# A change to a kernel

A Trainium2 kernel in raw Bass for eight cores. Each change is traced through the code before it is run; then its result is given, and at the end why.

## The inputs

From the reference program:

~~~python
kernel_name = 'mk_seq_postln_d1_jaxref_1024_54949a'
def setup_inputs(seed: int = 0):
    np.random.seed(seed)
    _w = jnp.asarray
    def _L0_attn_setup():
        import jax, jax.numpy as jnp
        import numpy as np
        DT = 1.0
        N_HEAD = 16
        key = jax.random.key(seed)
        ks = jax.random.split(key, 10)
        B, T, D = (2, 2048, 1024)
        s = 1.0 / np.sqrt(D)
        return {'x': jax.random.normal(ks[0], (B, T, D), dtype=jnp.float32), 'Wq': jax.random.uniform(ks[1], (D, D), jnp.float32, -s, s), 'bq': jnp.zeros((D,), jnp.float32), 'Wk': jax.random.uniform(ks[2], (D, D), jnp.float32, -s, s), 'bk': jnp.zeros((D,), jnp.float32), 'Wv': jax.random.uniform(ks[3], (D, D), jnp.float32, -s, s), 'bv': jnp.zeros((D,), jnp.float32), 'Wo': jax.random.uniform(ks[4], (D, D), jnp.float32, -s, s), 'bo': jnp.zeros((D,), jnp.float32), 'alpha': jnp.float32(0.01)}
    _L0_attn_in = _L0_attn_setup()
    def _L0_ffn_setup():
        import jax, jax.numpy as jnp
        import numpy as np
        BLOCK = 16
        _GRID = jnp.array([0.0, 0.5, 1.0, 1.5, 2.0, 3.0, 4.0, 6.0], dtype=jnp.float32)
        _MID = jnp.array([0.25, 0.75, 1.25, 1.75, 2.5, 3.5, 5.0], dtype=jnp.float32)
        def fp4_quant_dequant(x):
            shape = x.shape
            xb = x.reshape(shape[:-1] + (shape[-1] // BLOCK, BLOCK))
            scale = jnp.max(jnp.abs(xb), axis=-1, keepdims=True) / 6.0
            scale = jnp.maximum(scale, jnp.float32(1e-12))
            xn = xb / scale
            idx = jnp.searchsorted(_MID, jnp.abs(xn))
            q = _GRID[idx] * jnp.sign(xn) * scale
            return q.reshape(shape)
        def fp4_linear(x, w):
            xq = fp4_quant_dequant(x)
            wq = fp4_quant_dequant(w)
            return jnp.einsum('bsk,nk->bsn', xq, wq)
        key = jax.random.key(seed)
        k1, k2, k3, k4 = jax.random.split(key, 4)
        H, I = (1024, 2816)
        x = jax.random.normal(k1, (4, 4096, H), dtype=jnp.float32)
        w_gate = jax.random.normal(k2, (I, H), dtype=jnp.float32) * 0.02
        w_up = jax.random.normal(k3, (I, H), dtype=jnp.float32) * 0.02
        w_down = jax.random.normal(k4, (H, I), dtype=jnp.float32) * 0.02
        return {'x': x, 'w_gate': w_gate, 'w_up': w_up, 'w_down': w_down}
    _L0_ffn_in = _L0_ffn_setup()
    _d = {
        "L0_attn_x": _L0_attn_in["x"],
        "L0_attn_Wq": _L0_attn_in["Wq"],
        "L0_attn_bq": _L0_attn_in["bq"],
        "L0_attn_Wk": _L0_attn_in["Wk"],
        "L0_attn_bk": _L0_attn_in["bk"],
        "L0_attn_Wv": _L0_attn_in["Wv"],
        "L0_attn_bv": _L0_attn_in["bv"],
        "L0_attn_Wo": _L0_attn_in["Wo"],
        "L0_attn_bo": _L0_attn_in["bo"],
        "L0_attn_alpha": _L0_attn_in["alpha"],
        "L0_ffn_w_gate": _L0_ffn_in["w_gate"],
        "L0_ffn_w_up": _L0_ffn_in["w_up"],
        "L0_ffn_w_down": _L0_ffn_in["w_down"],
    }
    _x0 = _d["L0_attn_x"]
    _d["L0_attn_x"] = jax.random.normal(jax.random.fold_in(jax.random.key(seed), 1), (8, 2048, 1024), dtype=_x0.dtype)
    del _x0
    return _d
~~~

## The kernel

This version passes the check below. Parts that the changes do not touch are left out, as marked.

~~~python
import numpy as np
import concourse.bass as bass
import concourse.mybir as mybir
from concourse.bass_utils import run_bass_kernel_spmd
from contextlib import ExitStack
F32 = mybir.dt.float32
BF16 = mybir.dt.bfloat16
U16 = mybir.dt.uint16
AF = mybir.ActivationFunctionType
ALU = mybir.AluOpType
AX = mybir.AxisListType
T = 2048
D = 1024
NP = 8
NTT = T // 128
NCT = D // 128
QC = 512
NQC = T // QC
I_FF = 2816
HF = I_FF // 2
NIT = I_FF // 128
EPS = 1e-5
S_MUL = 2.0 ** 63 / 6.0
S_MIN = 1e-12 * 2.0 ** 63
X_MUL = (1.0 - 2.0 ** -24) * 2.0 ** -63
Q_MUL = 2.0 ** 63
UNITS = [(hp, qc) for hp in range(NP) for qc in range(NQC)]
NU = len(UNITS)
def unit_steps(qc):
    di = [4 * qc + i for i in range(4)]
    nd = [("N", k) for k in range(NTT) if k not in di]
    return (nd[0:3] + [("F", di[0], di[1])] + nd[3:6] + [("D", di[0], di[1])]
            + nd[6:9] + [("F", di[2], di[3])] + nd[9:12] + [("D", di[2], di[3])])
STEPS = [unit_steps(qc) for _, qc in UNITS]
S_RANK = [j - (j > 7) for j in range(16)]
FIRST_JOBS = []
# ... lines 37 to 41 left out
FIRST_BANK = (4, 5, 0, 1, 2, 3)
def unit_jobs():
    jobs = [[] for _ in range(NU)]
    jobs[0] = [("K", 1, 0), ("K", 1, 1)]
    jobs[1] = [("K", 1, 2), ("Q", 0, 3)]
    jobs[2] = [("K", 1, 3), ("Q", 1, 0)]
    jobs[3] = [("Q", 1, 1)]
    vj = [("V", g, 2 * t) for g in range(1, 4) for t in range(NTT // 2)]
    for u in range(NU - 2):
        if 0 < u < 24:
            n = 2 if u == 3 else 1
# ... lines 53 to 59 left out
JOBS = unit_jobs()
JOB_STEP = [[4 * (i * 4 // len(js)) for i in range(len(js))] for js in JOBS]
PASS_STEP = (0, 0, 0, 1, 1, 1, 2, 2)
ALL_JOBS = FIRST_JOBS + [job for js in JOBS for job in js]
PROJ_NO = {job: i + 1 for i, job in enumerate(ALL_JOBS)}
KV_NO = {job: i + 1 for i, job in enumerate(j for j in ALL_JOBS if j[0] != "Q")}
Q_NO = {job[1:]: i + 1 for i, job in enumerate(j for j in ALL_JOBS if j[0] == "Q")}
PB, DB = 4, 5
NPROJ = len(ALL_JOBS)
def bank_before(job):
    i = PROJ_NO[job] - 1
    if i < 6:
        return None
    if i < len(FIRST_JOBS):
        return ALL_JOBS[i - 6]
    return ALL_JOBS[12] if i == len(FIRST_JOBS) else ALL_JOBS[i - 1]
def v_no(g, kt):
    return KV_NO[("V", g, kt - kt % 2)]
CHUNKS = [(("g", "u")[i], n, 0) for n in range(NIT) for i in range(2)]
CHUNKS += [("d", n, h) for n in range(8) for h in range(2)]
NCH = len(CHUNKS)
Q_COST = (1.22, 0.25, 0.56, 1.23, 0.69, 0.43, 1.23)
def chunk_cols(k):
    return HF if CHUNKS[k][0] == "d" else D
def quant_cost(n, F):
    return Q_COST[n] * (1 if n == 1 else F / 1024.0) + 0.11
def step_cost(u, j):
    c = 0.75 * (j % 4 == 1)
    if j == 0 and u > 0:
        c += 0.75 * (2 if u > 24 else 1)
    if j == 6 and u > 1:
        c += 1.5
    for i, job in enumerate(JOBS[u]):
        if job[0] == "Q":
            c += 0.8 * (3 if 0 < job[2] < 3 else 2) * (j == JOB_STEP[u][i] + 4)
        else:
            c += 0.8 * (j == JOB_STEP[u][i] + 2)
    return c
def quant_plan():
    per, ends, k, n, have = [], [], 0, 0, 0.0
    for g in range(16 * NU):
        have += STEP_US - step_cost(g // 16, g % 16)
        count = 0
        while k < NCH and have > 0.5 * quant_cost(n, chunk_cols(k)):
            have -= quant_cost(n, chunk_cols(k))
            count += 1
# ... lines 106 to 112 left out
STEP_US = 1.43
QUANT_OPS, QUANT_END = quant_plan()
SEG = [(0, 4), (4, 4), (8, 3), (11, 4), (15, 4), (19, 3)]
def chunk_after(u, j):
    return min([k for k in range(NCH) if QUANT_END[k] >= 16 * u + j] or [NCH - 1])
GATE_LOADS = {}
for _c, _at in ((1, (24, 5)), (2, (25, 5)), (3, (26, 5)), (4, (28, 9))):
    GATE_LOADS.setdefault(chunk_after(*_at), []).append(_c)
W_SLOT = [5, 6, 7, 8] + [k % 6 for k in range(NTT - 4)]
W_TURN = [W_SLOT[:t + 1].count(W_SLOT[t]) for t in range(NTT)]
W_ALL = [W_SLOT.count(s) for s in range(9)]
RING = [("X", 1), ("X", 2), ("X", 3)]
# ... lines 125 to 128 left out
RING_NO = {use: i for i, use in enumerate(RING)}
RING_LOADS = {use: sum(i % 3 == n % 3 for i in range(3, n + 1)) for n, use in enumerate(RING)}
def ring_stores(n):
    return sum(i % 3 == n % 3 and RING[i][0] == "D" for i in range(n + 1))
FQ = [("X", 0), ("X", 1)]
for _t in range(NTT):
# ... lines 135 to 137 left out
FQ_AT = {c: 7 * i for i, c in enumerate(FQ)}
class Once:
    def __init__(self, e):
        self.e = e
        self.made = {}
    def wait_ge(self, sem, n):
        if n > self.made.get(sem, 0):
            self.e.wait_ge(sem, n)
            self.made[sem] = n
class Pump:
    def __init__(self):
        self.waiting = []
        self.count = {}
    def add(self, name, steps):
        self.waiting.append((name, steps))
        self.count[name] = 0
    def one(self):
        name, steps = self.waiting[0]
        cost = next(steps)
        self.count[name] += 1
        if self.count[name] == 7:
            self.waiting.pop(0)
        return cost
    def run(self, us):
        while self.waiting and us > 0.5:
            us -= self.one()
    def until(self, name, n):
        while self.count[name] < n:
            self.one()
def build_program():
    nc = bass.Bass("TRN2", target_bir_lowering=False)
    dram = lambda n, s, dt=F32, kind="ExternalInput": nc.dram_tensor(n, s, dt, kind=kind).ap()
    xT_h = dram("xT", [NQC, 128, NCT * QC])
    x_h = dram("x", [T, D])
    wq_h = dram("wq", [NP, 128, NCT * 128])
# ... lines 173 to 187 left out
    wds_d = dram("wd_scr", [8, 128, I_FF], BF16, "Internal")
    den_d = dram("den_scr", [2, 2 * QC], F32, "Internal")
    rec_d = dram("rec_scr", [2, 2 * QC], F32, "Internal")
    wg_r = wg_h.rearrange("(n q) c -> n q c", q=128)
    wu_r = wu_h.rearrange("(n q) c -> n q c", q=128)
# ... lines 193 to 200 left out
    def chunk_dram(k):
        kind, n, h = CHUNKS[k]
        if kind == "g":
            return wg_r[n], wgs_d[n]
        if kind == "u":
            return wu_r[n], wus_d[n]
        return wd_r[n, :, h * HF:(h + 1) * HF], wds_d[n, :, h * HF:(h + 1) * HF]
    es = ExitStack()
    with es:
        sem = lambda n: es.enter_context(nc.semaphore(n))
        sems = lambda n, k: [sem(f"{n}{i}") for i in range(k)]
        s_score = sem("score")
        s_diag = sem("diag")
        s_proj = sem("proj")
        s_av = sem("av")
        s_wo = sem("wo_mm")
        s_gate = sem("gate")
        s_up = sem("up")
        s_down = sem("down")
        s_exp = sem("exp")
        s_q0 = sem("q0")
        s_avc0 = sem("avc0")
        s_xa = sem("xa")
        s_va = sem("va")
        s_tabe = sem("tabe")
        s_x1 = sem("x1")
        s_silu = sem("silu")
        s_acc = sem("acc")
        s_outn = sem("outn")
        s_fin = sem("fin")
        s_set = sem("setup")
        s_one = sem("ones0")
        s_xv = sem("xv")
        s_vv = sem("vv")
        s_kv = sem("kv")
        s_qv = sem("qv")
        s_sd = sem("sd")
        s_avc1 = sem("avc1")
        s_div = sem("div")
        s_wq = sem("wquant")
        s_row = sem("row")
        s_mul = sem("mul")
        s_fq = sem("fquant")
        s_res = sem("res")
        s_last = sem("lastrow")
        s_iota = sem("iota")
        s_ones1 = sem("ones1")
        s_rec = sem("rec")
        s_pn = sem("pnorm")
        s_fn = sem("fnorm")
        d_c = sem("dC")
        d_bv = sem("dBV")
        d_bo = sem("dBO")
        d_x = [sems(f"dX{h}", 4) for h in range(2)]
        d_v0 = sems("dV0", 2)
        d_qk = sems("dQK", 2)
        d_v = sems("dV", 2)
        d_den = sem("dDen")
        d_cd = sem("dCD")
        d_rec = sem("dRec")
        d_bc = sem("dBC")
        d_wl = sems("dWL", 2)
        d_wt = sems("dWT", 2)
        d_ws = sems("dWS", 2)
        d_wo = sem("dWO")
        d_wg = sems("dWG", 6)
        d_wu = sems("dWU", 6)
        d_wd = sems("dWD", 2)
        d_row = sems("dRow", 9)
        d_x1 = sems("dX1S", 9)
        d_ring = sems("dRing", 3)
        d_out = sems("dOut", 3)
        d_xt = sems("dXT", 2)
        d_ht = [sems(f"dHT{h}", 2) for h in range(2)]
        d_fin = sems("dFin", 2)
        BASE = 16384
        KB = 1024
        def sb(name, cols, dt, off):
            size = cols * (4 if dt == F32 else 2)
            assert off % 32 == 0 and BASE + off + size <= 229344, (name, off, size)
            return nc.alloc_sbuf_tensor_at(name, [128, cols], dt, offset=BASE + off).ap()
        O_C = 0
        O_X = 17 * KB
        O_AT = O_X + 32 * KB
        O_R1 = O_AT + 32 * KB
        O_R2 = O_R1 + 44 * KB
        O_EV = O_R2 + 48 * KB
        O_QZ = O_EV + 10 * KB
# ... lines 289 to 306 left out
        sclA = tab[:, 1932:1944]
        xT = sb("xTs", NCT * T, BF16, O_X).rearrange("p (q c t) -> p q c t", q=NQC, t=QC)
        attnT = sb("attnT", NP * T, BF16, O_AT).rearrange("p (c t) -> p c t", t=T)
        wqk = [[sb(f"wqk{s}{w}", NCT * 128, BF16, O_R1 + (2 * s + w) * 2 * KB)
                .rearrange("p (c m) -> p c m", m=128) for w in range(2)] for s in range(2)]
        wvs = [sb(f"wvs{i}", NCT * 256, BF16, O_R1 + (8 + 4 * i) * KB).rearrange(
            "p (c m) -> p c m", m=256) for i in range(2)]
        VW = NTT * 4 * 144
        Vt = [sb("V0", VW, BF16, O_R1 + 16 * KB), sb("V1", VW, BF16, O_R2)]
        VV = [v.rearrange("p (k n d) -> p k n d", n=4, d=144) for v in Vt]
        KT = [sb("KT0", T, BF16, O_R1 + 34 * KB), sb("KT1", T, BF16, O_R2 + 18 * KB)]
        QR = [[sb(f"Q{i}{n}", QC, BF16, o + n * KB) for n in range(4)]
              for i, o in enumerate((O_R2 + 22 * KB, O_R2 + 26 * KB, O_R1 + 38 * KB))]
        PTR = 5
        PT = [sb(f"PT{i}", 2 * QC, BF16, O_R2 + (30 + 2 * i) * KB) for i in range(PTR)]
        SD = [sb(f"SD{i}", 2 * QC, F32, O_R2 + (40 + 4 * i) * KB) for i in range(2)]
        AVs = [[sb(f"AV{h}{i}", QC, F32, O_EV + (4 * i + 2 * h) * KB) for h in range(2)]
               for i in range(2)]
        recD = sb("recD", QC, F32, O_EV + 8 * KB)
        wst = [sb(f"wst{i}", HF, F32, O_QZ + 5632 * i) for i in range(2)]
        wqo = [sb(f"wqo{i}", HF, BF16, O_QZ + 11264 + 2816 * i) for i in range(2)]
        wtr = [sb(f"wtr{i}", HF, BF16, O_QZ + 16896 + 2816 * i) for i in range(2)]
        qr = sb("qr", 88, F32, O_QZ + 22528)
        qs = sb("qs", 88, F32, O_QZ + 22880)
        xst = [sb(f"xst{i}", NCT * QC, F32, o) for i, o in enumerate(
            (O_AT, O_AT + 16 * KB, O_R2, O_R2 + 30 * KB))]
        vst = sb("vst", NCT * 256, F32, O_QZ)
# ... lines 334 to 342 left out
        O_Z = O_R1 + 88 * KB
# ... lines 344 to 350 left out
        HB_WAS = ((), (0,), (0, 1))
        HQ_WAS = ((1, 2), (2,))
        HQT_WAS = ((3, 4), (4,))
        assert O_QZ == O_Z + 14 * KB
        stat2 = sb("stat2", 64, F32, O_C + 3 * KB)
        sg = [sb(f"sg{i}", QC, F32, O_C + 5 * KB + 2 * KB * i) for i in range(2)]
        x1q = [sb(f"x1q{i}", D, BF16, O_C + 9 * KB + 2 * KB * i) for i in range(2)]
        junk = sb("junk", D, BF16, O_C + 13 * KB)
        fr = sb("fr", 88, F32, O_C + 15 * KB)
        fs = sb("fs", 88, F32, O_C + 15 * KB + 384)
        ps = es.enter_context(nc.psum_tensor("ps", [128, 4096], F32)).ap()
# ... lines 362 to 370 left out
        def stripe_of(u, j):
            if STEPS[u][j][0] == "F":
                return 3
            return 1 if STEPS[u][j][1] < 4 * UNITS[u][1] else 2
        blk = lambda a: a.rearrange("p (b k) -> p b k", k=16)
        bcast = lambda a: a.unsqueeze(2).broadcast_to([128, a.shape[1], 16])
        quant_ops = (
            lambda e, x, o, r, s: e.tensor_reduce(
                out=r, in_=blk(x), axis=AX.X, op=ALU.max, apply_absolute_value=True),
            lambda e, x, o, r, s: e.tensor_scalar(
                out=s, in0=r, scalar1=S_MUL, scalar2=S_MIN, op0=ALU.mult, op1=ALU.max),
            lambda e, x, o, r, s: e.reciprocal(out=r, in_=s),
            lambda e, x, o, r, s: e.scalar_tensor_tensor(
                out=blk(x), in0=blk(x), scalar=X_MUL, in1=bcast(r), op0=ALU.mult, op1=ALU.mult),
            lambda e, x, o, r, s: e.tensor_scalar(
                out=o.bitcast(U16), in0=x.bitcast(U16)[:, 1::2], scalar1=32.0, scalar2=None,
# ... lines 387 to 390 left out
            lambda e, x, o, r, s: e.scalar_tensor_tensor(
                out=blk(o), in0=blk(o), scalar=Q_MUL, in1=bcast(s), op0=ALU.mult, op1=ALU.mult),
        )
        def pe(e):
            w = Once(e)
            def wait_bank(job):
                old = bank_before(job)
                if old is not None and old[0] == "Q":
                    w.wait_ge(s_qv, Q_NO[old[1:]])
                elif old is not None:
                    w.wait_ge(s_kv, KV_NO[old])
# ... lines 402 to 436 left out
            def proj_pass(job, i):
                (proj_v if job[0] == "V" else proj_qk)(job, i)
            def score(u, kt, half, n, q0, q1, out):
                r0 = 64 * half
                return e.matmul(
                    out=out, lhsT=KT[UNITS[u][0] % 2][r0:r0 + 64, kt * 128:(kt + 1) * 128],
                    rhs=QR[u % 3][n][r0:r0 + 64, q0:q1], start=True, stop=True,
                    tile_position=(r0, 0))
            def diag_half(u, j):
                hp, qc = UNITS[u]
                b, h = j // 4, j % 4
                if h == 0:
                    if u + b > 0:
                        w.wait_ge(s_sd, 4 * u + b)
                    else:
                        w.wait_ge(s_kv, KV_NO[ALL_JOBS[13]])
                    w.wait_ge(s_q0, Q_NO[(hp, qc)])
                    w.wait_ge(s_kv, KV_NO[("K", hp, qc)])
                else:
                    w.wait_ge(s_diag, 8 * u + 2 * b + 1)
                q0 = 256 * (b // 2)
                score(u, 4 * qc + b, h, 0, q0, q0 + 256,
                      bank(DB)[:, 256 * h:256 * h + 256]).then_inc(s_diag, 1)
            def score_step(u, j):
                hp, qc = UNITS[u]
                st, n = STEPS[u][j], stripe_of(u, j)
                r = 14 * u + S_RANK[j]
# ... lines 464 to 467 left out
                else:
                    w.wait_ge(s_kv, max(KV_NO[k] for k in FIRST_JOBS if k[0] != "Q"))
                    w.wait_ge(s_qv, Q_NO[(0, 2)])
                w.wait_ge(s_qv, Q_NO[(hp, qc)])
                for k in st[1:]:
                    w.wait_ge(s_kv, KV_NO[("K", hp, k // 4)])
# ... lines 474 to 508 left out
            for u in range(NU):
                for j in range(16):
                    if j % 4 < 2:
                        diag_half(u, j)
                    if STEPS[u][j][0] != "D":
                        score_step(u, j)
                    if j < 2 and u > 0:
                        av_step(u - 1, 14 + j)
                    elif j == 4:
# ... lines 518 to 525 left out
            for j in (14, 15):
                av_step(NU - 1, j)
            w.wait_ge(s_exp, 16 * NU)
            w.wait_ge(d_wo, 64)
            for tt in range(NTT):
                y = ps_y[tt % 2]
                if tt >= 2:
                    w.wait_ge(s_row, 4 * (tt - 2) + 1)
                w.wait_ge(s_div, 2 * (NU - 4 + tt // 4) + 2)
                for c in range(2):
                    e.matmul(out=y[:, 512 * c:512 * c + 512], lhsT=one33[0:33, :],
                             rhs=bo33[0:33, 512 * c:512 * c + 512], start=True, stop=False)
                for i in range(NCT):
                    for c in range(2):
                        mm = e.matmul(
                            out=y[:, 512 * c:512 * c + 512],
                            lhsT=attnT[:, i, tt * 128:(tt + 1) * 128],
                            rhs=wo[:, i, 512 * c:512 * c + 512],
                            start=False, stop=(i == NCT - 1))
                mm.then_inc(s_wo, 1)
            def gate_up(tt, ci):
                n0, nn = SEG[ci]
                n = 6 * tt + ci
                F = 128 * nn
# ... lines 550 to 564 left out
                else:
                    w.wait_ge(s_avc0, NU)
                    w.wait_ge(s_avc1, NU)
                for i in range(NCT):
                    mm = e.matmul(out=ps_u[n % 2][:, 0:F], lhsT=x1qT[tt % 2][:, i, :],
# ... lines 570 to 572 left out
            def down(tt):
# ... lines 574 to 585 left out
                for it, c in order:
                    if it == NIT // 2:
                        w.wait_ge(d_ht[1][tt % 2], 16 * (tt // 2 + 1))
                    mm = e.matmul(
                        out=y[:, 512 * c:512 * c + 512], lhsT=hqT[tt % 2][:, it, :],
                        rhs=wdT[:, 4 * c:4 * c + 4, it, :], start=(it == 0),
                        stop=(it == NIT - 1))
                    if it == NIT - 1 and (c == 1 or last):
                        mm.then_inc(s_down, 1)
            for tt in range(NTT):
# ... lines 596 to 600 left out
        def dve(e):
            w = Once(e)
            def weight_quant():
                for k in range(NCH):
                    s, F = k % 2, chunk_cols(k)
                    x, o = wst[s][:, 0:F], wqo[s][:, 0:F]
                    for n in range(7):
                        if n == 0:
                            w.wait_ge(d_wl[s], 16 * (k // 2 + 1))
                        if n == 4 and k >= 2:
                            w.wait_ge(d_wt[s], 16 * (k // 2))
                        w.wait_ge(s_wq, 7 * k + n)
                        quant_ops[n](e, x, o, qr[:, 0:F // 16], qs[:, 0:F // 16]).then_inc(s_wq, 1)
                        yield quant_cost(n, F)
            def x1_quant(tt):
                s = tt if tt < 4 else 1 + RING_NO[("X", tt)] % 3
                at, x, o = FQ_AT[("X", tt)], ring[s], x1q[tt % 2]
                for n in range(7):
                    if n == 0 and tt < 4:
                        w.wait_ge(d_x1[W_SLOT[tt]], 16)
                    elif n == 0:
                        w.wait_ge(d_ring[s - 1], 16 * RING_LOADS[("X", tt)])
                    if n == 4 and tt >= 2:
                        w.wait_ge(d_xt[tt % 2], 16 * (tt // 2))
                    w.wait_ge(s_fq, at + n)
                    quant_ops[n](e, x, o, fr[:, 0:64], fs[:, 0:64]).then_inc(s_fq, 1)
                    yield quant_cost(n, D)
            def h_quant(i):
                at, x, o = FQ_AT[("H", i)], hb[i % 3], hq[i % 2]
                for n in range(7):
                    if n == 0:
                        w.wait_ge(s_mul, 3 * i + 3)
                    if n == 4 and i >= 2:
                        w.wait_ge(d_ht[i % 2][(i // 2 - 1) % 2], 16 * ((i // 2 - 1) // 2 + 1))
                    if n == 4 and i < 2:
                        for r in HQ_WAS[i]:
                            w.wait_ge(d_x1[r], 16 * W_ALL[r])
# ... lines 638 to 643 left out
            e.tensor_scalar(out=bq8, in0=bqs, scalar1=0.125, scalar2=None,
                            op0=ALU.mult).then_inc(s_set, 1)
            e.tensor_scalar(out=aneg, in0=aneg, scalar1=-1.0, scalar2=None,
                            op0=ALU.mult).then_inc(s_set, 1)
            w.wait_ge(s_iota, 8)
            e.scalar_tensor_tensor(out=tab, in0=tab, scalar=-1.0, in1=tab, op0=ALU.mult,
                                   op1=ALU.max).then_inc(s_set, 1)
            e.memset(bo33[0:64, :], 0.0).then_inc(s_set, 1)
# ... lines 652 to 661 left out
            e.tensor_scalar(out=tab[:, 384:1920], in0=tab[:, 384:1920], scalar1=0.125,
                            scalar2=None, op0=ALU.mult).then_inc(s_set, 1)
            def cast_x(c):
                w.wait_ge(d_x[1][c], 16)
                for i in range(2):
                    lo = slice(2048 + 1024 * i, 3072 + 1024 * i)
                    e.tensor_copy(out=xT[:, c].rearrange("p c t -> p (c t)")[:, lo],
                                  in_=xst[c][:, lo]).then_inc(s_xv, 1)
            def evac_kv(job):
                pt = proj_bank(job)
# ... lines 672 to 687 left out
                        in1=bvb[:, g * 256:(g + 1) * 256].rearrange("p (n d) -> p n d", d=64)
                        .unsqueeze(1).broadcast_to([128, 2, 4, 64]),
                        op=ALU.add).then_inc(s_kv, 1)
            def evac_q(job):
                _, hp, c = job
                pt, qq = proj_bank(job), QR[(4 * hp + c) % 3]
                w.wait_ge(s_set, 10)
                w.wait_ge(s_q0, Q_NO[(hp, c)])
                kinds = [(n, st) for n, ok, st in ((3, True, strM), (1, c > 0, strB),
                                                   (2, c < 3, strA)) if ok]
                for n, st in kinds:
                    i = e.scalar_tensor_tensor(out=qq[n], in0=pt, scalar=bqs[:, hp:hp + 1],
                                               in1=st, op0=ALU.add, op1=ALU.mult)
                i.then_inc(s_qv, 1)
            def scale_diag(u, b):
                n = b // 2
                x0 = 128 * (1 - b % 2)
                w.wait_ge(s_diag, 8 * u + 2 * b + 2)
                if u > 0 and b % 2 == 0:
                    w.wait_ge(s_exp, 16 * (u - 1) + 8 * n + 8)
                e.tensor_tensor(
                    out=SD[n][:, 512 * (b % 2):512 * (b % 2) + 512].rearrange(
                        "p (h q) -> p h q", h=2),
                    in0=bank(DB).rearrange("p (h q) -> p h q", h=2),
                    in1=toep[:, x0:x0 + 256].unsqueeze(1).broadcast_to([128, 2, 256]),
                    op=ALU.mult).then_inc(s_sd, 1)
            def copy_av(u):
                w.wait_ge(s_av, 16 * u + 16)
                if u >= 2:
                    w.wait_ge(s_div, 2 * (u - 2) + 2)
                if u >= 24:
                    e.tensor_copy(out=AVs[u % 2][0], in_=ps_av[0]).then_inc(s_avc0, 1)
                e.tensor_copy(out=AVs[u % 2][1], in_=ps_av[1]).then_inc(s_avc1, 1)
            def divide(u):
                hp, qc = UNITS[u]
                w.wait_ge(d_bc, 32 * (u + 1))
                for h in range(2):
                    lo = slice(64 * h, 64 * h + 64)
                    e.tensor_tensor(out=attnT[lo, hp, qc * QC:(qc + 1) * QC],
                                    in0=AVs[u % 2][h][lo, :], in1=recD[lo, :],
                                    op=ALU.mult).then_inc(s_div, 1)
            cast_x(0)
            w.wait_ge(d_v0[1], 16)
            for i in range(2):
                lo = slice(1024 + 512 * i, 1536 + 512 * i)
                e.tensor_copy(out=wvs[0].rearrange("p c m -> p (c m)")[:, lo],
                              in_=vst[:, lo]).then_inc(s_vv, 1)
            for i, job in enumerate(FIRST_JOBS):
                if i in (3, 7, 11):
                    cast_x((i + 1) // 4)
                (evac_q if job[0] == "Q" else evac_kv)(job)
            wq = weight_quant()
            for u in range(NU):
                for j in range(16):
                    if j % 4 == 1:
                        scale_diag(u, j // 4)
                    if j == 0 and u > 0:
                        copy_av(u - 1)
                    if j == 6 and u > 1:
                        divide(u - 2)
                    for job, m in zip(JOBS[u], JOB_STEP[u]):
                        if job[0] == "Q" and j == m + 4:
                            evac_q(job)
                        if job[0] != "Q" and j == m + 2:
                            evac_kv(job)
                    for _ in range(QUANT_OPS[16 * u + j]):
                        next(wq)
            copy_av(NU - 1)
            pump = Pump()
            for tt in range(NTT):
                if tt in (3, 7):
                    divide(NU - 2 + tt // 7)
                row, o = wrow[W_SLOT[tt]], 16 * (tt % 4)
                c = lambda i, n: stat2[:, o + i:o + i + n]
                w.wait_ge(d_row[W_SLOT[tt]], 16 * W_TURN[tt])
                w.wait_ge(s_wo, tt + 1)
                e.tensor_tensor(out=row, in0=ps_y[tt % 2], in1=row, op=ALU.add).then_inc(s_row, 1)
                w.wait_ge(s_row, 4 * tt + 1)
                if tt >= 4:
                    w.wait_ge(s_x1, tt - 3)
                for h in range(2):
                    e.bn_stats(out=c(6 * h, 6), in_=row[:, 512 * h:512 * h + 512]).then_inc(s_row, 1)
                w.wait_ge(s_row, 4 * tt + 3)
                e.bn_aggr(out=c(12, 2), in_=c(0, 12)).then_inc(s_row, 1)
                if tt in (3, 4):
                    pump.add(("X", tt - 3), x1_quant(tt - 3))
                if tt > 2:
                    pump.run(1.3)
            pump.until(("X", 1), 7)
            def product(tt, ci):
                n0, nn = SEG[ci]
                n, half, F = 6 * tt + ci, ci // 3, 128 * nn
                hi = 2 * tt + half
                c0 = (n0 - 11 * half) * 128
                if ci % 3 == 0 and hi >= 3:
                    pump.until(("H", hi - 3), 5)
                    w.wait_ge(s_fq, FQ_AT[("H", hi - 3)] + 5)
                if ci % 3 == 0 and hi < 3:
                    w.wait_ge(s_div, 2 * NU)
                    for r in HB_WAS[hi]:
                        w.wait_ge(d_x1[r], 16 * W_ALL[r])
                w.wait_ge(s_silu, n + 1)
                w.wait_ge(s_up, n + 1)
                e.tensor_tensor(out=hb[hi % 3][:, c0:c0 + F], in0=sg[n % 2][:, 0:F],
                                in1=ps_u[n % 2][:, 0:F], op=ALU.mult).then_inc(s_mul, 1)
            def add_row(tt):
                use = ("D", tt)
                row = ring[1 + RING_NO[use] % 3]
                w.wait_ge(d_ring[RING_NO[use] % 3], 16 * RING_LOADS[use])
                w.wait_ge(s_down, tt + 1)
                e.tensor_tensor(out=row, in0=ps_y[tt % 2], in1=row, op=ALU.add).then_inc(s_res, 1)
            for tt in range(NTT):
                pump.until(("X", tt), 7)
                for ci in range(6):
                    product(tt, ci)
                    if ci % 3 == 2:
                        pump.add(("H", 2 * tt + ci // 3), h_quant(2 * tt + ci // 3))
                    if ci == 5 and tt + 2 < NTT:
                        pump.add(("X", tt + 2), x1_quant(tt + 2))
                    pump.run(0.216 * 4 * SEG[(ci + 1) % 6][1] - 0.75 if ci < 5 else 8.5)
# ... lines 808 to 815 left out
            for h in range(2):
                lo = slice(512 * h, 512 * h + 512)
                w.wait_ge(s_down, NTT + h)
                e.tensor_tensor(out=row[:, lo], in0=y[:, lo], in1=row[:, lo],
                                op=ALU.add).then_inc(s_last, 1)
                w.wait_ge(s_last, 2 * h + 1)
                e.bn_stats(out=stat2[:, 6 * h:6 * h + 6], in_=row[:, lo]).then_inc(s_last, 1)
            w.wait_ge(s_last, 4)
            e.bn_aggr(out=stat2[:, 12:14], in_=stat2[:, 0:12]).then_inc(s_last, 1)
            w.wait_ge(s_last, 5)
            e.tensor_scalar(out=stat2[:, 0:1], in0=stat2[:, 12:13], scalar1=-1.0, scalar2=None,
                            op0=ALU.mult).then_inc(s_last, 1)
            e.tensor_scalar(out=stat2[:, 1:2], in0=stat2[:, 13:14], scalar1=EPS, scalar2=None,
                            op0=ALU.add).then_inc(s_last, 1)
            w.wait_ge(s_fn, 6 * (NTT - 1) + 2)
            e.tensor_scalar(out=row[:, 512:1024], in0=row[:, 512:1024], scalar1=stat2[:, 14:15],
                            scalar2=stat2[:, 15:16], op0=ALU.mult,
                            op1=ALU.add).then_inc(s_last, 1)
        def act(e):
# ... lines 835 to 837 left out
            def cast_x(c):
                w.wait_ge(d_x[0][c], 16)
                for i in range(2):
                    lo = slice(1024 * i, 1024 * i + 1024)
                    e.activation(out=xT[:, c].rearrange("p c t -> p (c t)")[:, lo],
                                 in_=xst[c][:, lo], func=AF.Identity).then_inc(s_xa, 1)
            def plain_q(job):
                _, hp, c = job
                w.wait_ge(s_set, 2)
                w.wait_ge(s_proj, PROJ_NO[job])
                if 4 * hp + c >= 3:
                    w.wait_ge(s_score, 14 * (4 * hp + c - 2))
                    w.wait_ge(s_diag, 8 * (4 * hp + c - 2))
                e.activation(out=QR[(4 * hp + c) % 3][0], in_=proj_bank(job), func=AF.Identity,
                             bias=bq8[:, hp:hp + 1], scale=0.125).then_inc(s_q0, 1)
            def exp_step(u, j):
                hp, qc = UNITS[u]
                g, st = 16 * u + j, STEPS[u][j]
                pt = PT[g % PTR]
# ... lines 857 to 866 left out
                if st[0] == "N":
                    before = st[1] < 4 * qc
                    m = 4 * qc - st[1] - 1 if before else st[1] - 4 * qc - 4
                    e.activation(out=pt, in_=src, func=AF.Exp,
                                 scale=(sclB if before else sclA)[:, m:m + 1]).then_inc(s_exp, 1)
# ... lines 872 to 879 left out
            def copy_av(u):
                w.wait_ge(s_av, 16 * u + 16)
                if u >= 2:
                    w.wait_ge(s_div, 2 * (u - 2) + 2)
                e.activation(out=AVs[u % 2][0], in_=ps_av[0], func=AF.Identity).then_inc(s_avc0, 1)
            cast_x(0)
            w.wait_ge(d_v0[0], 16)
            for i in range(2):
                lo = slice(512 * i, 512 * i + 512)
                e.activation(out=wvs[0].rearrange("p c m -> p (c m)")[:, lo], in_=vst[:, lo],
                             func=AF.Identity).then_inc(s_va, 1)
            for c in range(3):
                plain_q(("Q", 0, c))
                cast_x(c + 1)
            for u in range(NU):
                for j in range(16):
                    for job, m in zip(JOBS[u], JOB_STEP[u]):
                        if job[0] == "Q" and j == m + 4:
                            plain_q(job)
                    exp_step(u, j)
                    if j == 0 and 0 < u <= 24:
                        copy_av(u - 1)
            def load_up(c):
                n0, nn = SEG[c]
                w.wait_ge(d_ws[0], 16 * NCH // 2)
                w.wait_ge(d_ws[1], 16 * NCH // 2)
                w.wait_ge(s_av, 16 * NU)
                e.dma_start(out=flat(wuT[:, n0:n0 + nn]),
                            in_=wus_r[:, n0:n0 + nn, :]).then_inc(d_wu[c], 16)
            def norm_row(tt):
                row, o = wrow[W_SLOT[tt]], 16 * (tt % 4)
                w.wait_ge(s_pn, 4 * tt + 4)
                e.activation(out=row, in_=row, func=AF.Identity, scale=stat2[:, o + 14:o + 15],
                             bias=stat2[:, o + 15:o + 16]).then_inc(s_x1, 1)
            def silu(tt, ci):
                n, F = 6 * tt + ci, 128 * SEG[ci][1]
                w.wait_ge(s_gate, n + 1)
                if n >= 2:
                    w.wait_ge(s_mul, n - 1)
                e.activation(out=sg[n % 2][:, 0:F], in_=ps_g[n % 2][:, 0:F],
                             func=AF.Silu).then_inc(s_silu, 1)
            def sums(tt):
                row, o = ring[1 + RING_NO[("D", tt)] % 3], 8 * (tt % 8)
                w.wait_ge(s_res, tt + 1)
                if tt > 0:
                    w.wait_ge(s_acc, 2 * tt)
                e.activation(out=junk, in_=row, func=AF.Identity,
                             accum_out=stat[:, o:o + 1]).then_inc(s_acc, 1)
                w.wait_ge(s_acc, 2 * tt + 1)
                e.activation(out=junk, in_=row, func=AF.Square,
                             accum_out=stat[:, o + 1:o + 2]).then_inc(s_acc, 1)
            def norm_out(tt):
                row, o = ring[1 + RING_NO[("D", tt)] % 3], 8 * (tt % 8)
                w.wait_ge(s_fn, 6 * tt + 6)
                e.activation(out=row, in_=row, func=AF.Identity, scale=stat[:, o + 6:o + 7],
                             bias=stat[:, o + 7:o + 8]).then_inc(s_outn, 1)
# ... lines 936 to 939 left out
            for tt in range(NTT):
                for ci in range(6):
                    silu(tt, ci)
                    if tt == 0 and ci == 0:
                        norm_row(NTT - 1)
                    if tt >= 2 and ci == 1:
                        norm_out(tt - 2)
                if tt >= 1:
# ... lines 948 to 953 left out
        def pool(e):
            w = Once(e)
            def load_qk(hp):
                if hp >= 2:
                    w.wait_ge(s_proj, PROJ_NO[("Q", hp - 2, 3)])
                for i, h in enumerate((wq_h, wk_h)):
                    e.dma_start(out=wqk[hp % 2][i], in_=h[hp].rearrange(
                        "p (c m) -> p c m", m=128)).then_inc(d_qk[hp % 2], 16)
            def load_v(g):
                if g >= 2:
                    w.wait_ge(s_proj, PROJ_NO[("V", g - 2, NTT - 2)])
                e.dma_start(out=wvs[g % 2], in_=wv_h[g].rearrange(
                    "p (c m) -> p c m", m=256)).then_inc(d_v[g % 2], 16)
            def iota(c0, c1, pattern, base, cm):
                e.iota(out=tab[:, c0:c1], pattern=pattern, base=base, channel_multiplier=cm,
                       allow_small_or_imprecise_dtypes=True).then_inc(s_iota, 1)
            load_qk(0)
            iota(0, 384, [[1, 384]], -128, -1)
            iota(384, 896, [[1, 512]], 0, 0)
            iota(896, 1408, [[-1, 512]], 511, 0)
            iota(1408, 1664, [[-1, 256]], 255, 0)
            iota(1664, 1920, [[1, 256]], 0, 0)
            iota(1920, 1932, [[128, 12]], 128, -1)
            iota(1932, 1944, [[128, 12]], 1, 1)
            e.memset(nhalf, -0.5)
            e.memset(none8, -1.0).then_inc(s_iota, 1)
            w.wait_ge(d_x[0][2], 16)
            load_qk(1)
            load_v(1)
            w.wait_ge(s_xa, 6)
            w.wait_ge(s_xv, 6)
            e.memset(Vt[1].rearrange("p (k d) -> p k d", d=72)[:, :, 64:72], 1.0).then_inc(s_ones1, 1)
            load_v(2)
            w.wait_ge(s_iota, 8)
            def reciprocals(u):
                s = u % 2
                w.wait_ge(s_avc0, u + 1)
                w.wait_ge(s_avc1, u + 1)
                for h, r in enumerate((64, 56)):
                    e.dma_start(out=den_d[s:s + 1, h * QC:(h + 1) * QC],
                                in_=AVs[s][h][r:r + 1, :]).then_inc(d_den, 16)
                w.wait_ge(d_den, 32 * (u + 1))
                w.wait_ge(s_rec, u)
                e.dma_start(out=cD, in_=den_d[s].rearrange("(p j) -> p j", j=8)).then_inc(d_cd, 16)
                w.wait_ge(d_cd, 16 * (u + 1))
                w.wait_ge(d_rec, 16 * u)
                e.tensor_tensor(out=cR, in0=cD, in1=none8, op=ALU.pow).then_inc(s_rec, 1)
                w.wait_ge(s_rec, u + 1)
                e.dma_start(out=rec_d[s].rearrange("(p j) -> p j", j=8), in_=cR).then_inc(d_rec, 16)
            def spread(u):
                w.wait_ge(d_rec, 16 * (u + 1))
                w.wait_ge(s_div, 2 * u)
                for h in range(2):
                    e.dma_start(out=recD[64 * h:64 * h + 64, :],
                                in_=rec_d[u % 2:u % 2 + 1, h * QC:(h + 1) * QC]
                                .broadcast_to([64, QC])).then_inc(d_bc, 16)
            def load_wo(i):
                w.wait_ge(s_proj, NPROJ)
                e.dma_start(out=wo[:, 2 * i:2 * i + 2],
                            in_=wo_r[:, 2 * i:2 * i + 2]).then_inc(d_wo, 16)
            for u in range(NU):
                for job in JOBS[u - 1] if u > 0 else ():
                    if job[0] == "Q" and job[2] == 3 and job[1] + 2 < NP:
                        load_qk(job[1] + 2)
                    if job == ("V", 1, NTT - 2):
                        load_v(3)
                if u == 30:
                    load_wo(0)
                    load_wo(1)
                if u > 0:
                    reciprocals(u - 1)
                    spread(u - 1)
                if u == 30:
                    load_wo(2)
                    load_wo(3)
            reciprocals(NU - 1)
            def row_norm(tt):
                o = 16 * (tt % 4)
                c = lambda i: stat2[:, o + i:o + i + 1]
                w.wait_ge(s_row, 4 * tt + 4)
                e.tensor_scalar(out=c(1), in0=c(13), scalar1=1.0, scalar2=EPS, op0=ALU.mult,
                                op1=ALU.add).then_inc(s_pn, 1)
                w.wait_ge(s_pn, 4 * tt + 1)
                e.tensor_tensor(out=c(14), in0=c(1), in1=nhalf, op=ALU.pow).then_inc(s_pn, 1)
                w.wait_ge(s_pn, 4 * tt + 2)
                e.tensor_tensor(out=c(0), in0=c(12), in1=c(14), op=ALU.mult).then_inc(s_pn, 1)
                w.wait_ge(s_pn, 4 * tt + 3)
                e.tensor_scalar(out=c(15), in0=c(0), scalar1=-1.0, scalar2=0.0, op0=ALU.mult,
                                op1=ALU.add).then_inc(s_pn, 1)
            def store_x1(tt):
                s = W_SLOT[tt]
                w.wait_ge(s_x1, tt + 1)
                e.dma_start(out=x1_r[tt], in_=wrow[s]).then_inc(d_x1[s], 16)
            for tt in range(NTT):
                row_norm(tt)
                if tt == 2:
                    spread(NU - 1)
                store_x1(tt)
            for tt in range(NTT - 1):
                o = 8 * (tt % 8)
                c = lambda i: stat[:, o + i:o + i + 1]
                w.wait_ge(s_acc, 2 * tt + 2)
                e.tensor_scalar(out=c(2), in0=c(0), scalar1=-1.0 / D, scalar2=0.0, op0=ALU.mult,
                                op1=ALU.add).then_inc(s_fn, 1)
                w.wait_ge(s_fn, 6 * tt + 1)
                e.tensor_scalar(out=c(3), in0=c(1), scalar1=1.0 / D, scalar2=EPS, op0=ALU.mult,
                                op1=ALU.add).then_inc(s_fn, 1)
                w.wait_ge(s_fn, 6 * tt + 2)
                e.tensor_tensor(out=c(4), in0=c(2), in1=c(2), op=ALU.mult).then_inc(s_fn, 1)
                w.wait_ge(s_fn, 6 * tt + 3)
                e.tensor_tensor(out=c(5), in0=c(3), in1=c(4), op=ALU.subtract).then_inc(s_fn, 1)
                w.wait_ge(s_fn, 6 * tt + 4)
                e.tensor_tensor(out=c(6), in0=c(5), in1=nhalf, op=ALU.pow).then_inc(s_fn, 1)
                w.wait_ge(s_fn, 6 * tt + 5)
                e.tensor_tensor(out=c(7), in0=c(2), in1=c(6), op=ALU.mult).then_inc(s_fn, 1)
                s = RING_NO[("D", tt)] % 3
                w.wait_ge(s_outn, tt + 1)
                e.dma_start(out=out_r[tt], in_=ring[1 + s]).then_inc(d_out[s], 16)
            n0 = 6 * (NTT - 1)
            w.wait_ge(s_last, 7)
            e.tensor_tensor(out=stat2[:, 14:15], in0=stat2[:, 1:2], in1=nhalf,
                            op=ALU.pow).then_inc(s_fn, 1)
            w.wait_ge(s_fn, n0 + 1)
            e.tensor_tensor(out=stat2[:, 15:16], in0=stat2[:, 0:1], in1=stat2[:, 14:15],
                            op=ALU.mult).then_inc(s_fn, 1)
            w.wait_ge(s_fin, 1)
            e.dma_start(out=out_r[NTT - 1][:, 0:512],
                        in_=ring[1 + RING_NO[("D", NTT - 1)] % 3][:, 0:512]).then_inc(d_fin[0], 16)
        def sp(e):
            w = Once(e)
            for dst, src in ((bqs, bq_h), (bks, bk_h), (aneg, al_h)):
                e.dma_start(out=dst, in_=src).then_inc(d_c, 16)
            for r0 in (0, 32):
                e.dma_start(out=bof[r0:r0 + 1, :], in_=bo_h).then_inc(d_bo, 16)
            def load_x(c):
                for h in range(2):
                    lo = slice(2048 * h, 2048 * h + 2048)
                    e.dma_start(out=xst[c][:, lo], in_=xT_h[c][:, lo]).then_inc(d_x[h][c], 16)
            load_x(0)
            for h in range(2):
                lo = slice(1024 * h, 1024 * h + 1024)
                e.dma_start(out=vst[:, lo], in_=wv_h[0][:, lo]).then_inc(d_v0[h], 16)
            e.dma_start(out=bvb, in_=bv_h).then_inc(d_bv, 16)
            for c in range(1, 4):
                load_x(c)
            def load_chunk(k):
                F = chunk_cols(k)
                if k >= 2:
                    w.wait_ge(s_wq, 7 * (k - 2) + 5)
                else:
                    w.wait_ge(s_va, 2)
                    w.wait_ge(s_vv, 2)
                e.dma_start(out=wst[k % 2][:, 0:F], in_=chunk_dram(k)[0]).then_inc(d_wl[k % 2], 16)
# ... lines 1107 to 1159 left out
            def load_ring(use):
                n = RING_NO[use]
                s, tt = n % 3, use[1]
                if RING[n - 3][0] == "X":
                    w.wait_ge(s_fq, FQ_AT[RING[n - 3]] + 5)
                else:
                    w.wait_ge(d_out[s], 16 * ring_stores(n - 3))
                w.wait_ge(d_x1[W_SLOT[tt]], 16 * W_TURN[tt])
                e.dma_start(out=ring[1 + s], in_=x1_r[tt]).then_inc(d_ring[s], 16)
            def turn_x1(tt):
                w.wait_ge(s_fq, FQ_AT[("X", tt)] + 7)
                if tt >= 2:
                    w.wait_ge(s_up, 6 * (tt - 1))
                else:
                    w.wait_ge(s_exp, 16 * NU)
                e.dma_start_transpose(out=x1qT[tt % 2], in_=x1q[tt % 2]).then_inc(d_xt[tt % 2], 16)
            def turn_h(tt, half):
                w.wait_ge(s_fq, FQ_AT[("H", 2 * tt + half)] + 7)
                if tt >= 2:
                    w.wait_ge(s_down, tt - 1)
                else:
                    for r in HQT_WAS[tt]:
                        w.wait_ge(d_x1[r], 16 * W_ALL[r])
                e.dma_start_transpose(out=hqT[tt % 2][:, 11 * half:11 * half + 11, :],
                                      in_=hq[half]).then_inc(d_ht[half][tt % 2], 16)
# ... lines 1185 to 1220 left out
def kernel(L0_attn_x, L0_attn_Wq, L0_attn_bq, L0_attn_Wk, L0_attn_bk,
# ... lines 1222 to 1225 left out
    B = x.shape[0]
    def pairs(w):
        return f32(np.asarray(w).T.reshape(NCT, 128, NP, 128).transpose(2, 1, 0, 3)
                   .reshape(NP, 128, NCT * 128))
    ins = {
# ... lines 1231 to 1237 left out
        "bv_b": f32(np.tile(np.asarray(L0_attn_bv).reshape(1, D), (128, 1))),
        "bo_b": f32(np.asarray(L0_attn_bo).reshape(1, D)),
        "alpha_b": f32(np.tile(np.asarray(L0_attn_alpha).reshape(1, 1), (128, 1))),
# ... lines 1241 to 1243 left out
    in_maps = [dict(ins, x=f32(x[b]),
                    xT=f32(x[b].T.reshape(NCT, 128, NQC, QC).transpose(2, 1, 0, 3)
                           .reshape(NQC, 128, NCT * QC))) for b in range(B)]
    res = run_bass_kernel_spmd(nc, in_maps, core_ids=list(range(B)))
    out = np.stack([res.results[b]["out"] for b in range(B)], axis=0)
    return out.astype(np.float32)
~~~

## The check

Each version is built for the chip and then run in the instruction-level simulator with its race detector on. The run must end, and the outputs must be finite and agree with the reference within bounds. A version can fail by a data race, a semaphore race, a deadlock, NaN or inf, wrong values, a read of memory that it has not written, or a refusal by the build. The simulator fills memory that was never written with NaN and refuses most reads of bytes that still belong to an earlier tile.

## Change 1, to the kernel above

~~~diff
--- before.py
+++ after.py
@@ -236,7 +236,6 @@
         s_qv = sem("qv")
         s_sd = sem("sd")
         s_avc1 = sem("avc1")
-        s_div = sem("div")
         s_wq = sem("wquant")
         s_row = sem("row")
         s_mul = sem("mul")
@@ -246,6 +245,7 @@
         s_iota = sem("iota")
         s_ones1 = sem("ones1")
         s_rec = sem("rec")
+        s_div = sem("div")
         s_pn = sem("pnorm")
         s_fn = sem("fnorm")
         d_c = sem("dC")
@@ -718,14 +718,6 @@
                 if u >= 24:
                     e.tensor_copy(out=AVs[u % 2][0], in_=ps_av[0]).then_inc(s_avc0, 1)
                 e.tensor_copy(out=AVs[u % 2][1], in_=ps_av[1]).then_inc(s_avc1, 1)
-            def divide(u):
-                hp, qc = UNITS[u]
-                w.wait_ge(d_bc, 32 * (u + 1))
-                for h in range(2):
-                    lo = slice(64 * h, 64 * h + 64)
-                    e.tensor_tensor(out=attnT[lo, hp, qc * QC:(qc + 1) * QC],
-                                    in0=AVs[u % 2][h][lo, :], in1=recD[lo, :],
-                                    op=ALU.mult).then_inc(s_div, 1)
             cast_x(0)
             w.wait_ge(d_v0[1], 16)
             for i in range(2):
@@ -743,8 +735,6 @@
                         scale_diag(u, j // 4)
                     if j == 0 and u > 0:
                         copy_av(u - 1)
-                    if j == 6 and u > 1:
-                        divide(u - 2)
                     for job, m in zip(JOBS[u], JOB_STEP[u]):
                         if job[0] == "Q" and j == m + 4:
                             evac_q(job)
@@ -755,8 +745,6 @@
             copy_av(NU - 1)
             pump = Pump()
             for tt in range(NTT):
-                if tt in (3, 7):
-                    divide(NU - 2 + tt // 7)
                 row, o = wrow[W_SLOT[tt]], 16 * (tt % 4)
                 c = lambda i, n: stat2[:, o + i:o + i + n]
                 w.wait_ge(d_row[W_SLOT[tt]], 16 * W_TURN[tt])
@@ -985,14 +973,25 @@
             e.memset(Vt[1].rearrange("p (k d) -> p k d", d=72)[:, :, 64:72], 1.0).then_inc(s_ones1, 1)
             load_v(2)
             w.wait_ge(s_iota, 8)
-            def reciprocals(u):
+            def divide(u):
+                hp, qc = UNITS[u]
+                w.wait_ge(d_bc, 32 * (u + 1))
+                for h in range(2):
+                    lo = slice(64 * h, 64 * h + 64)
+                    e.tensor_tensor(out=attnT[lo, hp, qc * QC:(qc + 1) * QC],
+                                    in0=AVs[u % 2][h][lo, :], in1=recD[lo, :],
+                                    op=ALU.mult).then_inc(s_div, 1)
+            def denominators(u):
                 s = u % 2
                 w.wait_ge(s_avc0, u + 1)
                 w.wait_ge(s_avc1, u + 1)
                 for h, r in enumerate((64, 56)):
                     e.dma_start(out=den_d[s:s + 1, h * QC:(h + 1) * QC],
                                 in_=AVs[s][h][r:r + 1, :]).then_inc(d_den, 16)
+            def reciprocals(u):
+                s = u % 2
                 w.wait_ge(d_den, 32 * (u + 1))
+                w.wait_ge(s_div, 2 * u)
                 w.wait_ge(s_rec, u)
                 e.dma_start(out=cD, in_=den_d[s].rearrange("(p j) -> p j", j=8)).then_inc(d_cd, 16)
                 w.wait_ge(d_cd, 16 * (u + 1))
@@ -1021,12 +1020,18 @@
                     load_wo(0)
                     load_wo(1)
                 if u > 0:
+                    denominators(u - 1)
+                    if u > 1:
+                        divide(u - 2)
                     reciprocals(u - 1)
                     spread(u - 1)
                 if u == 30:
                     load_wo(2)
                     load_wo(3)
+            denominators(NU - 1)
+            divide(NU - 2)
             reciprocals(NU - 1)
+            spread(NU - 1)
             def row_norm(tt):
                 o = 16 * (tt % 4)
                 c = lambda i: stat2[:, o + i:o + i + 1]
@@ -1046,9 +1051,10 @@
                 e.dma_start(out=x1_r[tt], in_=wrow[s]).then_inc(d_x1[s], 16)
             for tt in range(NTT):
                 row_norm(tt)
-                if tt == 2:
-                    spread(NU - 1)
                 store_x1(tt)
+                if tt == 1:
+                    divide(NU - 1)
+                    w.wait_ge(s_div, 2 * NU)
             for tt in range(NTT - 1):
                 o = 8 * (tt % 8)
                 c = lambda i: stat[:, o + i:o + i + 1]
~~~

### Trace

1. The diff, hunk by hunk.
- `s_div` is allocated later, after `s_rec`; only the semaphore's number changes.
- The DVE's `divide` definition goes. It wrote `attnT`, read `AVs` and `recD`, waited `d_bc`, incremented `s_div`.
- The call at `j == 6 and u > 1` goes from the DVE loop.
- The calls at `tt in (3, 7)` go from the DVE tail.
- On GpSimd, `divide` is defined with the same body; `reciprocals` is split into `denominators` (`AVs` rows to `den_d`) and the rest, with a new `w.wait_ge(s_div, 2 * u)`.
- The GpSimd loop order becomes denominators(u-1), divide(u-2), reciprocals(u-1), spread(u-1); after it come denominators(31), divide(30), reciprocals(31), spread(31).
- The tail drops spread at `tt == 2` and adds divide(31) and a wait of 64 after `store_x1(1)`.

2. Operands. `divide` multiplies `AVs[u % 2][h][lo, :]` (F32, SBUF at O_EV) by `recD[lo, :]` (F32, SBUF) into `attnT[lo, hp, ...]` (BF16, SBUF). No operand is in PSUM, which the Trainium skill's PSUM page bars to GpSimd. Both inputs and the output start at partition 0 or 64, the same for all three. GpSimd already runs `tensor_tensor` with `ALU.pow` here. F32 inputs with a BF16 output fall under the elementwise path, computed in fp32. The operands are legal.

3. Waits for `d_bc`. `spread(u)` adds two increments of 16, so `32 * (u + 1)` after spread(u). Trips on GpSimd: u=1: denominators(0), reciprocals(0), spread(0). u=2: denominators(1), divide(0) waits d_bc 32, met by spread(0). reciprocals(1) then waits s_div 2, met by divide(0)'s two multiplies. spread(1) waits d_rec 32 and s_div 2. u=17: denominators(16), divide(15) waits 512, reciprocals(16) waits s_div 32 = 2·16, met by divides 0..15. Last: u=31: denominators(30), divide(29), reciprocals(30) waits 60, spread(30). After the loop denominators(31), divide(30) waits 992, reciprocals(31) waits 62, spread(31). Then divide(31) waits 1024. Each is preceded in program order by its source.

4. Does a shared `d_bc` mix the DMAs of two spreads? spread(u) waits s_div 2u, which needs divide(u-1), which waited d_bc 32u. So all earlier increments have landed before new ones start; the two within one spread are awaited together in full. Clean.

5. `d_den`, now with denominators(u) issued before divide(u-1). denominators(u) adds 32, reciprocals(u) waits `32 * (u + 1)`. Before denominators(u+1) starts, GpSimd has passed reciprocals(u)'s wait in program order. Never more than one pair in flight. `den_d[s]` slot reuse: denominators(u) writes slot u%2, last read by the cD load of u-2, completed by d_cd 16(u-1). The order holds.

6. `cD`, `cR`, `rec_d`: reciprocals keeps `s_rec`, `d_cd`, `d_rec` waits. rec_d[s] written at u was read by spread(u-2), whose completion divide(u-2) awaited through d_bc 32(u-1), earlier on GpSimd. This is at least as strong as before.

7. WAR on `AVs[u%2]`. DVE and ACT `copy_av(u)` wait `s_div, 2 * (u - 2) + 2`, that is divide(u-2) done. They also overwrite the rows 64 and 56 that denominators(u-2) reads by DMA; divide(u-2) follows reciprocals(u-2)'s d_den wait on the same engine, so s_div covers that DMA. Is the DVE's own wait still real now that another engine increments? It was semaphore based and the count is the same. Reads by divide(u): it runs after denominators(u), which waited `s_avc0, u+1` and `s_avc1, u+1`, so the data is visible on GpSimd. For divide(u-2), earlier still.

8. Deadlock: the longest loop. DVE copy_av(u-1), at unit u, j 0, waits s_div 2(u-3)+2, that is divide(u-3). divide(u-3) is issued after denominators(u-2), which needs s_avc0/1 ≥ u-1, that is copy_av(u-2) at unit u-1. At DVE unit u, copy_av(u-2) has already been issued at unit u-1. GpSimd needs nothing else from the DVE beyond it. Ordering in numbers: copy_av(2) (unit 3) needs divide(0); divide(0) needs denominators(1), that is copy_av(1) (unit 2). Fine. Last: copy_av(31) after the loop needs divide(29), which sits in u=31 after denominators(30), that is copy_av(30) at unit 31. It closes. Other waits ahead of these in GpSimd: load_qk and load_v(3) at loop u wait s_proj for jobs of earlier units; load_wo(0) at u=30 waits `s_proj, NPROJ`. Jobs are in units up to u < NU-2 =30, so the PE must finish the jobs of units through 29. The PE at unit 29 needs av_step of 28 and PSUM freed by copy_av(27) or (28); copy_av(28) at unit 29 needs divide(26), issued at loop u=28. copy_av(29) at unit 30 needs divide(27), issued at loop u=29, before load_wo. No cycle.

9. Tail. GpSimd divide(30) and spread(31) now precede all row norms. divide(31) sits after `store_x1(1)`. PE: y for tt waits `s_div, 2 * (28 + tt // 4) + 2`: tt 0–3 need 58, tt 4–7 60, tt 8–11 62, tt 12–15 64. tt 0–3 needs divide(28), tt 4 divide(29), tt 8 divide(30), all before the tail. tt 12 needs divide(31), after store_x1(1). store_x1(1) waits s_x1 2, from ACT norm_row(1), needing s_pn 8 and PE rows 0–1. These need s_div 58 only. No cycle. row_norm(1) waits s_row 8, made by the DVE. DVE row tt=0: previously divided at tt 3 and 7; it waits d_row and s_wo only. d_row loads (load_row is left out) may depend on other things; the old divide(30) on DVE at tt=3 is now earlier, so nothing it enabled is later. divide(31) was at tt=7; now after store_x1(1), also early.

10. Overlaid memory: does anything reuse `recD`, `AVs` or `attnT` under waits that relied on DVE order? O_EV lies between O_R2 and O_QZ; `O_Z = O_R1 + 88 KB`, with O_R2 = O_R1+44, O_EV = O_R1+92, O_QZ = O_R1+102 = O_Z+14. So buffers at O_Z onward (hb among them) cover the SD end and AVs/recD. product waits `s_div, 2 * NU` for hi<3, on the DVE, explicitly. Was any other overwriter relying on DVE program order? `wrow` slots and ring layouts are in lines 334–350, left out. The x1 writers in the tail: `w.wait_ge(s_div, ...)` on the DVE row path is absent, but the DVE writes `row` after `d_row`, a DMA by load_row, which is left out. A load_row into an AV region would have needed an SP wait that covers the divides even before, since SP is another engine than the DVE; an s_div count still means the same divides finished. `HB_WAS` and `HQ_WAS` use `d_x1[r]`: store_x1 of a slot used to follow the DVE write of the row. hq write at n==4 for i<2 waits d_x1 of slots 1, 2 or 2 up to `W_ALL`; it runs after product(0), whose s_div 64 wait precedes it on the DVE.

11. `attnT` readers/overwriters. The PE reads under s_div counts, satisfied by in-order GpSimd divides? s_div ≥ 2(u)+2 must mean divide(u) and all before finished. GpSimd cores can run ahead, but an instruction completes when all eight signal; can later increments arrive first? spread(u) and reciprocals(u) wait s_div 2u between divides, so divides u-1 and u never overlap; two halves of one divide are both needed for the count. After the attention, later overwriters of attnT (x1qT, weights) are gated by s_wo or s_up, which follow the reads. The write of attnT over xst (O_AT): divide(0) follows s_avc0, which follows the casts of x.

12. GpSimd neighbours. The page warns that consecutive Pool instructions are no barrier between cores. divide's neighbours: DMA issue before it and, after it, the cD load, then `pow` on cD, waited on d_cd. divide's inputs come by d_bc and s_avc semaphores. recD overwritten by spread(u) waits s_div 2u. In the tail, `row_norm(2)` touches stat2 only. The added `w.wait_ge(s_div, 2 * NU)` after divide(31) is met by its own increments.

13. `Once` caching: GpSimd's w made no s_div waits beyond monotone ones; spread(u)'s wait 2u repeats reciprocals' and is elided soundly. The DVE's w retains copy_av waits to 60 and then product's 64.

14. `s_rec` wait u before the cD load: prior pow complete. Does DVE shared-port contention matter? Only timing.

15. Weighing. Nothing printed yields a fault. The riskiest access is divide on GpSimd reading `recD` and `AVs` written by DMA, ACT and DVE; `w.wait_ge(d_bc, 32 * (u + 1))` and the earlier s_avc waits close it, and `w.wait_ge(s_div, 2 * (u - 2) + 2)` closes its reuse. The residue lies in load_row and the layout lines left out, whose counts keep their meaning. The forecast is a pass.

Verdict before the run: it passes the check (chance of passing: 85 in 100).

### Result

The version passed the check. It also gave the right result on a Trainium2 chip.

## Why change 1 passed

A near version failed with a data race:

~~~text
RaceCondition: Serialization hazard (Pool instruction with Q7 core 0 reading SBUF partitions 64-79 then Pool instruction with Q7 core 4 reading SBUF partitions 64-79): the earlier instruction is Pool instruction #33 and engine Pool is only synchronized with Pool instructions through #24 when the current instruction issues; two Q7 cores both reading, or both writing, the same 16 SBUF partitions at the same time can corrupt data and hang the Pool engine (seen on trn2 hardware). Make the Pool engine wait for the earlier instruction's completion before it issues the current one.
Earlier instruction:
[cut]
~~~

From that version to this one:

~~~diff
--- before.py
+++ after.py
@@ -992,4 +992,5 @@
                 s = u % 2
                 w.wait_ge(d_den, 32 * (u + 1))
+                w.wait_ge(s_div, 2 * u)
                 w.wait_ge(s_rec, u)
                 e.dma_start(out=cD, in_=den_d[s].rearrange("(p j) -> p j", j=8)).then_inc(d_cd, 16)
@@ -1054,4 +1055,5 @@
                 if tt == 1:
                     divide(NU - 1)
+                    w.wait_ge(s_div, 2 * NU)
             for tt in range(NTT - 1):
                 o = 8 * (tt % 8)
~~~

The change could most easily break on the Pool engine between `divide` and the next full-height Pool instruction. The h=1 multiply starts at partition 64, so its core 0 works on partitions 64-79. In `reciprocals`, the view `"(p j) -> p j", j=8` of 1024 values gives `cD` 128 partitions from 0, so core 4 reads 64-79 in the `pow`. The message states the deciding rule: two cores must not both read, or both write, the same 16 partitions at the same time. The skill's GPSIMD page adds that consecutive Pool instructions are no barrier between cores.

`w.wait_ge(s_div, 2 * u)` before the cD load makes Pool wait for divide(u-1). `w.wait_ge(s_div, 2 * NU)` does the same between divide(31) and row_norm(2). The near version lacks both lines. Its message shows core 0, then core 4, on 64-79, as this pair would. The pair is not named, but the numbers fit loop trip u=2: with DMAs counted, the h=1 multiply of divide(0) is the ninth Pool instruction after the `pow` of reciprocals(0), which an s_rec wait covers, as #33 is the ninth after #24. There, `spread`'s own s_div wait comes after the `pow`, and d_cd orders only a DMA.

In the opposite order, `w.wait_ge(s_rec, u + 1)` protects `pow` before `divide`, and `store_x1(1)` (s_x1, behind s_pn 8) protects row_norm(1) before divide(31). In the earlier kernel `divide` ran on the DVE.

The trace in hindsight. The pass was foreseen, but its decisive hazard was not reached: no step asks which Q7 cores share partitions.

Step 11 quotes the wait that matters, `s_div 2u`, only to keep divides apart. Step 12 cites the right warning, then closes `pow` as "waited on d_cd"; that wait covers the cD load, while `s_div` orders the multiply.

Step 12 is false in "row_norm(2) touches stat2 only": its `pow` also reads `nhalf`. It treats the 64 wait as merely "met by its own increments", missing that it separates divide(31) from row_norm(2).

Steps 8, 9 and 10 lean on left-out job, load_row and layout lines; the run shows no deadlock or race there. Step 11 is unsupported where it lists x1qT among overwriters of attnT gated by `s_wo` or `s_up`: for tt < 2 `turn_x1` waits for s_fq and s_exp instead, and the address of x1qT is not printed. The wait counts of steps 3 to 9 recount correctly.

To carry over. When half-height work starting at partition 64 moves onto Pool beside full-height Pool instructions, count the Q7 cores from each operand's start and check that a completion wait separates any two whose different cores touch the same 16 partitions, reads included.
